# Quantised inverted-bottleneck convolution block followed by a two-layer Mamba block

A Trainium2 kernel in Tile, and a series of changes to it. Each change is traced through the code, then its result is given.

The first phase walks 32 images through expansion, depthwise taps on TensorE or VectorE, squeeze-and-excite gating and projection, and stores the residual sum of each image in `x1d`. The second phase cuts each image into four chunks of 784 columns and runs each chunk through two Mamba layers; one layer of one chunk is a unit, which has 24 scan iterations, and its `prepare` and `finish` steps are placed at fixed iterations through `todo` and `early`. Most matmul results of that phase pass through the two PSUM slots of `pp`, those of `reduce` through a bank of their own, and VectorE runs the scans and shares the elementwise work with GpSimd and ScalarE. `B`, `C`, `delta` and `u` go through DRAM tiles and are fetched back broadcast over partitions. The last phase turns `stats` into a batch norm of `pred` and adds `x1d`; the framework's recorded dependencies and slot releases order the engines throughout.

## The inputs

The reference program's inputs, by name, type and shape:

~~~text
x: float32 [32, 96, 56, 56]
L0_conv_w1: float32 [576, 96, 1, 1]
L0_conv_g1: float32 [576]
L0_conv_b1: float32 [576]
L0_conv_m1: float32 [576]
L0_conv_v1: float32 [576]
L0_conv_w2: float32 [576, 1, 3, 3]
L0_conv_g2: float32 [576]
L0_conv_b2: float32 [576]
L0_conv_m2: float32 [576]
L0_conv_v2: float32 [576]
L0_conv_se_w1: float32 [24, 576, 1, 1]
L0_conv_se_b1: float32 [24]
L0_conv_se_w2: float32 [576, 24, 1, 1]
L0_conv_se_b2: float32 [576]
L0_conv_w3: float32 [96, 576, 1, 1]
L0_conv_g3: float32 [96]
L0_conv_b3: float32 [96]
L0_conv_m3: float32 [96]
L0_conv_v3: float32 [96]
L1_conv_ln_g: float32 [2, 96]
L1_conv_ln_b: float32 [2, 96]
L1_conv_in_w: float32 [2, 96, 384]
L1_conv_conv_w: float32 [2, 192, 4]
L1_conv_conv_b: float32 [2, 192]
L1_conv_xproj_w: float32 [2, 192, 38]
L1_conv_dt_w: float32 [2, 6, 192]
L1_conv_dt_b: float32 [2, 192]
L1_conv_A_log: float32 [2, 192, 16]
L1_conv_Dp: float32 [2, 192]
L1_conv_out_w: float32 [2, 192, 96]
L1_conv_gp_w: float32 [96, 96]
L1_conv_gp_b: float32 [96]
L1_conv_fus_w: float32 [96, 192]
L1_conv_fus_b: float32 [96]
L1_conv_bn_g: float32 [96]
L1_conv_bn_b: float32 [96]
~~~

## The kernel

This version passes the check below.

~~~python
import math
from contextlib import ExitStack
import numpy as np
import concourse.bass as bass
import concourse.tile as tile
from concourse import bass_isa, mybir
from concourse._compat import with_exitstack
from concourse.masks import make_identity
F32 = mybir.dt.float32
AF = mybir.ActivationFunctionType
ALU = mybir.AluOpType
AX = mybir.AxisListType
PSUM = bass.MemoryType.PSUM
DRAM = bass.MemoryType.DRAM
EPS = 1e-5
B, C, H, W = 32, 96, 56, 56
L = H * W
HID, RED = 576, 24
NCT = 5
CTP = [128, 128, 128, 128, 64]
NL, NS, DIN, RANK, KC = 2, 16, 192, 6, 4
LC = 784
HB = LC // 2
LP = 512
NQ = L // LC
RB = HB // W
DG = 8
DB, SN = 32, 4
SG = NS // SN
NB = DIN // 64
NT = 2 * NB * SG
TK = 112
NK = LC // TK
ROUND = 12582912.0
PE_TILES = (0, 1)
FOLD = NCT - 1
SEEN = [(ct, r) for ct in PE_TILES for r in range(4)] + [(ct, 0) for ct in range(NCT) if ct not in PE_TILES]
NSEE = len(SEEN)
G1, B1, M1, V1, G2, B2, M2, V2, SEB2, TAP = 0, 1, 2, 3, 4, 5, 6, 7, 8, 9
NHP = TAP + 9
G3, B3, M3, V3, GPB, FUSB, BNG, BNB, LNG, LNB = 0, 1, 2, 3, 4, 5, 6, 7, 8, 10
NCP = 12
@with_exitstack
def conv_mamba_kernel(ctx, tc, a, out):
    nc = tc.nc
    v, s, g, pe, sp = nc.vector, nc.scalar, nc.gpsimd, nc.tensor, nc.sync
    const = ctx.enter_context(tc.tile_pool(name="const", bufs=1))
    dram = ctx.enter_context(tc.tile_pool(name="dram", bufs=1, space=DRAM))
    def halves(ap):
        return ap.rearrange("p (a l) -> p a l", a=2)
    x1d = [dram.tile([C, L], F32, name=f"x1d{b}", tag=f"x1d{b}") for b in range(B)]
    pred = [dram.tile([C, L], F32, name=f"pred{b}", tag=f"pred{b}") for b in range(B)]
    def load(name, shape):
        t = const.tile(list(shape), F32, name=name, tag=name)
        sp.dma_start(t, a[name])
        return t
    cp = load("cp", [C, NCP])
    epsc = const.tile([128, 1], F32, name="epsc", tag="epsc")
    v.memset(epsc, EPS)
    gpw = load("gpw", [C, C])
    fusw = load("fusw", [C, 2, C])
    g2 = const.tile([C, B], F32, name="g2", tag="g2")
    stats = const.tile([C, B * NQ * 2, 6], F32, name="stats", tag="stats")
    def bn_fold(pool, gam, bet, mean, var, p, n, name):
        inv = pool.tile([p, n], F32, name=f"inv{name}", tag=f"inv{name}")
        sh = pool.tile([p, n], F32, name=f"sh{name}", tag=f"sh{name}")
        s.activation(inv, var, AF.Sqrt, bias=epsc[:p])
        v.reciprocal(inv, inv)
        v.tensor_mul(inv, inv, gam)
        v.tensor_mul(sh, mean, inv)
        v.tensor_sub(sh, bet, sh)
        return inv, sh
    with ExitStack() as ph:
        wts = ph.enter_context(tc.tile_pool(name="l0w", bufs=1))
        small = ph.enter_context(tc.tile_pool(name="l0s", bufs=2))
        xin = ph.enter_context(tc.tile_pool(name="l0x", bufs=3))
        hp3 = ph.enter_context(tc.tile_pool(name="l0hp", bufs=1))
        hid = ph.enter_context(tc.tile_pool(name="l0h", bufs=13))
        xo = ph.enter_context(tc.tile_pool(name="l0o", bufs=2))
        dps = ph.enter_context(tc.tile_pool(name="l0d", bufs=4, space=PSUM))
        mm = ph.enter_context(tc.tile_pool(name="mm", bufs=2, space=PSUM))
        def banks(name):
            return mm.tile([128, 2, 512], F32, name=name, tag="mm")
        def loadw(name, shape):
            t = wts.tile(list(shape), F32, name=name, tag=name)
            sp.dma_start(t, a[name])
            return t
        def wtile(name, shape):
            return wts.tile(list(shape), F32, name=name, tag=name)
        hp = loadw("hp", [128, NCT, NHP])
        w1 = loadw("w1", [C, HID])
        w3 = loadw("w3", [128, NCT, C])
        sew1 = loadw("sew1", [128, NCT, RED])
        sew2 = loadw("sew2", [RED, NCT, 128])
        seb1 = loadw("seb1", [RED, 1])
        def fake_quant(w, p, shape, name):
            mx = small.tile([p, 1], F32, name=f"mx{name}", tag=f"mx{name}", bufs=1)
            sc = small.tile([p, 1], F32, name=f"sc{name}", tag=f"sc{name}", bufs=1)
            rs = small.tile([p, 1], F32, name=f"rs{name}", tag=f"rs{name}", bufs=1)
            q = small.tile([p, *shape], F32, name=f"q{name}", tag=f"q{name}", bufs=1)
            axis = AX.X if len(shape) == 1 else AX.XY
            v.tensor_reduce(mx, w, axis, ALU.max, apply_absolute_value=True)
            g.partition_all_reduce(sc, mx, p, bass_isa.ReduceOp.max)
            v.tensor_scalar(sc, sc, 1.0 / 127.0, None, ALU.mult)
            v.reciprocal(rs, sc)
            v.tensor_scalar(q, w, rs, None, ALU.mult)
            v.tensor_scalar(q, q, ROUND, ROUND, ALU.add, ALU.subtract)
            v.tensor_scalar(q, q, sc, None, ALU.mult)
            v.tensor_sub(q, q, w)
            v.tensor_add(w, w, q)
        fake_quant(w1, C, [HID], "w1")
        fake_quant(hp[:, :, TAP : TAP + 9], 128, [NCT, 9], "w2")
        fake_quant(w3, 128, [NCT, C], "w3")
        inv1, sh1 = bn_fold(wts, hp[:, :, G1], hp[:, :, B1], hp[:, :, M1], hp[:, :, V1], 128, NCT, "1")
        inv2, sh2 = bn_fold(wts, hp[:, :, G2], hp[:, :, B2], hp[:, :, M2], hp[:, :, V2], 128, NCT, "2")
        inv3, sh3 = bn_fold(wts, cp[:, G3 : G3 + 1], cp[:, B3 : B3 + 1], cp[:, M3 : M3 + 1], cp[:, V3 : V3 + 1], C, 1, "3")
        def turned(name, t, shape):
            to = wtile(name, [128, NSEE, *shape])
            for e, (ct, r) in enumerate(SEEN):
                if ct == FOLD:
                    parts = [(slice(h * 64, h * 64 + 64), slice(0, 64)) for h in range(2)]
                elif r == 0:
                    parts = [(slice(0, 128), slice(0, 128))]
                else:
                    parts = [
                        (slice(q * 32, q * 32 + 32), slice((q - r) % 4 * 32, (q - r) % 4 * 32 + 32)) for q in range(4)
                    ]
                for rows, src in parts:
                    sp.dma_start(to[rows, e], t[src, ct])
            return to
        def folded(name, t):
            to = wtile(name, [128, t.shape[-1]])
            for h in range(2):
                sp.dma_start(to[h * 64 : h * 64 + 64], t[:64])
            return to
        finv = folded("finv", inv1[:, FOLD : FOLD + 1])
        fsh = folded("fsh", sh1[:, FOLD : FOLD + 1])
        ftap = folded("ftap", hp[:, FOLD, TAP : TAP + 9])
        tinv = turned("tinv", inv2.unsqueeze(2), [1])
        tsh = turned("tsh", sh2.unsqueeze(2), [1])
        tseb = turned("tseb", hp[:, :, SEB2 : SEB2 + 1], [1])
        tw3 = turned("tw3", w3, [C])
        tsew1 = turned("tsew1", sew1, [RED])
        tsew2 = wtile("tsew2", [RED, NSEE, 128])
        for e, (ct, r) in enumerate(SEEN):
            for q in range(4):
                src = q % 2 * 32 if ct == FOLD else (q - r) % 4 * 32
                v.tensor_copy(tsew2[:, e, q * 32 : q * 32 + 32], sew2[:, ct, src : src + 32])
        eye0 = wtile("eye0", [128, 128])
        make_identity(nc, eye0)
        eye32 = wtile("eye32", [128, 32])
        v.tensor_reduce(eye32, eye0.rearrange("p (g m) -> p m g", m=32), AX.X, ALU.add)
        diag = wtile("diag", [128, len(PE_TILES), 9, 32])
        for n, ct in enumerate(PE_TILES):
            for t in range(9):
                v.tensor_scalar(diag[:, n, t, :], eye32, hp[:, ct, TAP + t : TAP + t + 1], None, ALU.mult)
        NHB = 3
        hpad = []
        for i in range(NHB):
            t = hp3.tile([128, H + 2, W + 2], F32, name=f"hpad{i}", tag=f"hpad{i}")
            v.memset(t, 0.0)
            hpad.append(t)
        hfold = hp3.tile([128, H // 2 + 2, W + 2], F32, name="hfold", tag="hfold")
        v.memset(hfold, 0.0)
        xs, maps, h2s, pools, se = {}, {}, {}, {}, {}
        def load_x(b):
            if b < B:
                xs[b] = xin.tile([C, L], F32, name=f"x{b}", tag="x")
                sp.dma_start(xs[b], a["x"][b])
        def expand(b, ct, qs):
            if not 0 <= b < B:
                return
            p = CTP[ct]
            if qs[0] == 0:
                maps[b, ct] = hpad[len(maps) % NHB]
            hb = maps[b, ct]
            for q in qs:
                ps = banks(f"c1_{b}_{ct}_{q}")
                for k in range(2):
                    c0 = q * LC + k * HB
                    pe.matmul(ps[:p, k, :HB], w1[:, ct * 128 : ct * 128 + p], xs[b][:, c0 : c0 + HB], start=True, stop=True)
                r0 = 1 + q * 2 * RB
                s.activation(
                    hb[:p, r0 : r0 + 2 * RB, 1 : W + 1].rearrange("p (a r) w -> p a r w", a=2),
                    ps[:p, :, :HB].rearrange("p a (r w) -> p a r w", w=W),
                    AF.Silu, bias=sh1[:p, ct : ct + 1], scale=inv1[:p, ct : ct + 1],
                )
        def expand_fold(b):
            if not 0 <= b < B:
                return
            w = w1[:, FOLD * 128 : FOLD * 128 + 64]
            for m in range(2):
                ps = banks(f"cf_{b}_{m}")
                for k in range(2):
                    for h in range(2):
                        c0 = h * 2 * LC + m * LC + k * HB
                        pe.matmul(ps[h * 64 : h * 64 + 64, k, :HB], w, xs[b][:, c0 : c0 + HB], start=True, stop=True)
                r0 = 1 + m * 2 * RB
                s.activation(
                    hfold[:, r0 : r0 + 2 * RB, 1 : W + 1].rearrange("p (a r) w -> p a r w", a=2),
                    ps[:, :, :HB].rearrange("p a (r w) -> p a r w", w=W), AF.Silu, bias=fsh, scale=finv,
                )
            ps = banks(f"ch_{b}")
            for h in range(2):
                r, row = slice(h * 64, h * 64 + 64), H // 2 - h
                pe.matmul(ps[r, 0, :W], w, xs[b][:, row * W : row * W + W], start=True, stop=True)
            for h in range(2):
                r = slice(h * 64, h * 64 + 64)
                s.activation(hfold[r, 0 if h else H // 2 + 1, 1 : W + 1], ps[r, 0, :W], AF.Silu, bias=fsh[r], scale=finv[r])
        def h2(b, ct, half):
            t = h2s[b, ct, half] = hid.tile([128, 4, HB], F32, name=f"h2_{b}_{ct}_{half}", tag="h2")
            return t
        def pooled(b, ct, r, half):
            if b not in pools:
                pools[b] = small.tile([128, 2, NSEE], F32, name=f"pool{b}", tag="pool", bufs=3)
            return pools[b][:, half, SEEN.index((ct, r)) : SEEN.index((ct, r)) + 1]
        def taps_pe(b, ct, half):
            if not 0 <= b < B:
                return
            n, hb = PE_TILES.index(ct), maps[b, ct]
            ps = [dps.tile([128, 512], F32, name=f"dw_{b}_{ct}_{half}_{r}", tag="dw") for r in range(4)]
            for t in range(9):
                dy, dx = divmod(t, 3)
                for r in range(4):
                    r0 = half * (H // 2) + r * RB + dy
                    for gr in range(4):
                        src, to = slice(gr * 32, gr * 32 + 32), (gr + r) % 4 * 32
                        pe.matmul(
                            ps[r][to : to + 32, :HB], diag[src, n, t, :], hb[src, r0 : r0 + RB, dx : dx + W],
                            start=t == 0, stop=t == 8, skip_group_check=True,
                        )
            to = h2(b, ct, half)
            for r in range(4):
                e = SEEN.index((ct, r))
                s.activation(
                    to[:, r, :], ps[r][:, :HB], AF.Silu, bias=tsh[:, e], scale=tinv[:, e], accum_out=pooled(b, ct, r, half)
                )
        def taps_dve(b, ct, half, ts):
            if not 0 <= b < B:
                return
            p, hb = CTP[ct], maps[b, ct]
            if ts[0] == 0:
                h2(b, ct, half)
            acc = h2s[b, ct, half][:p].rearrange("p r (y w) -> p (r y) w", w=W)
            for t in ts:
                dy, dx = divmod(t, 3)
                r0 = half * (H // 2) + dy
                src = hb[:p, r0 : r0 + H // 2, dx : dx + W]
                tap = hp[:p, ct, TAP + t : TAP + t + 1]
                if t == 0:
                    v.tensor_scalar(acc, src, tap, None, ALU.mult)
                else:
                    v.scalar_tensor_tensor(acc, src, tap, acc, ALU.mult, ALU.add)
        def taps_fold(b, ts):
            if not 0 <= b < B:
                return
            if ts[0] == 0:
                h2(b, FOLD, 0)
            acc = h2s[b, FOLD, 0].rearrange("p r (y w) -> p (r y) w", w=W)
            for t in ts:
                dy, dx = divmod(t, 3)
                src, tap = hfold[:, dy : dy + H // 2, dx : dx + W], ftap[:, t : t + 1]
                if t == 0:
                    v.tensor_scalar(acc, src, tap, None, ALU.mult)
                else:
                    v.scalar_tensor_tensor(acc, src, tap, acc, ALU.mult, ALU.add)
        def silu_dve(b, ct, half):
            if not 0 <= b < B:
                return
            e = SEEN.index((ct, 0))
            t = h2s[b, ct, half]
            s.activation(t, t, AF.Silu, bias=tsh[:, e], scale=tinv[:, e], accum_out=pooled(b, ct, 0, half))
        def squeeze(b):
            if not 0 <= b < B:
                return
            d = se[b] = {}
            hsum = d["hsum"] = small.tile([128, NSEE], F32, name=f"hsum{b}", tag="hsum")
            pool = pools.pop(b)
            v.tensor_add(hsum[:, : NSEE - 1], pool[:, 0, : NSEE - 1], pool[:, 1, : NSEE - 1])
            v.tensor_copy(hsum[:, NSEE - 1 :], pool[:, 0, NSEE - 1 :])
        def excite1(b):
            if not 0 <= b < B:
                return
            d = se[b]
            p1 = banks(f"se1_{b}")
            for e in range(NSEE):
                pe.matmul(p1[:RED, 0, 0:1], tsew1[:, e, :], d["hsum"][:, e : e + 1], start=e == 0, stop=e == NSEE - 1)
            s1 = d["s1"] = small.tile([RED, 1], F32, name=f"s1_{b}", tag="s1")
            s.activation(s1, p1[:RED, 0, 0:1], AF.Silu, bias=seb1, scale=1.0 / L)
        def excite2(b):
            if not 0 <= b < B:
                return
            d = se[b]
            p2 = banks(f"se2_{b}")
            for e in range(NSEE):
                pe.matmul(p2[:, 0, e : e + 1], tsew2[:, e, :], d["s1"], start=True, stop=True)
            gate = d["gate"] = small.tile([128, NSEE], F32, name=f"gate{b}", tag="gate")
            v.tensor_add(gate, tseb.rearrange("p e o -> p (e o)"), p2[:, 0, :NSEE])
            s.activation(gate, gate, AF.Sigmoid)
        def gated_w3(b):
            if not 0 <= b < B:
                return
            w3s = se[b]["w3s"] = small.tile([128, NSEE, C], F32, name=f"w3s{b}", tag="w3s", bufs=1)
            v.tensor_mul(w3s, tw3, se[b]["gate"].unsqueeze(2).to_broadcast([128, NSEE, C]))
            se[b]["xsum"] = small.tile([C, NQ], F32, name=f"xsum{b}", tag="xsum")
        def project(b, half):
            if not 0 <= b < B:
                return
            w3s = se[b]["w3s"]
            for q in (2 * half, 2 * half + 1):
                ps = banks(f"c3_{b}_{q}")
                for k in range(2):
                    r = 2 * (q - 2 * half) + k
                    for ct in range(NCT):
                        e = SEEN.index((ct, r if ct in PE_TILES else 0))
                        p = slice(half * 64, half * 64 + 64) if ct == FOLD else slice(0, 128)
                        h = h2s[b, ct, 0 if ct == FOLD else half]
                        pe.matmul(ps[:C, k, :HB], w3s[p, e, :], h[p, r, :], start=ct == 0, stop=ct == NCT - 1)
                x1 = se[b]["x1", q] = xo.tile([C, LC], F32, name=f"x1_{b}_{q}", tag="x1")
                s.activation(halves(x1), ps[:C, :, :HB], AF.Identity, bias=sh3, scale=inv3)
                g.tensor_add(x1, x1, xs[b][:, q * LC : (q + 1) * LC])
                sp.dma_start(x1d[b][:, q * LC : (q + 1) * LC], x1)
        def sum_x(b, half):
            if not 0 <= b < B:
                return
            for q in (2 * half, 2 * half + 1):
                v.tensor_reduce(se[b]["xsum"][:, q : q + 1], se[b].pop(("x1", q)), AX.X, ALU.add)
            if half == 1:
                xm = se[b]["xm"] = small.tile([C, 1], F32, name=f"xmean{b}", tag="xmean")
                v.tensor_reduce(xm, se[b]["xsum"], AX.X, ALU.add)
        def global_branch(b):
            if not 0 <= b < B:
                return
            d = se.pop(b)
            p3 = banks(f"gp_{b}")
            pe.matmul(p3[:C, 0, 0:1], gpw, d["xm"], start=True, stop=True)
            gp = small.tile([C, 1], F32, name=f"gp{b}", tag="gp")
            s.activation(gp, p3[:C, 0, 0:1], AF.Relu, bias=cp[:, GPB : GPB + 1], scale=1.0 / L)
            pe.matmul(p3[:C, 1, 0:1], fusw[:, 1, :], gp, start=True, stop=True)
            s.activation(g2[:, b : b + 1], p3[:C, 1, 0:1], AF.Identity, bias=cp[:, FUSB : FUSB + 1])
            xs.pop(b)
        P0, P1 = PE_TILES
        D0, D1 = (ct for ct in range(NCT) if ct not in PE_TILES and ct != FOLD)
        load_x(0)
        load_x(1)
        with tc.manual_schedule():
            expand(0, D0, range(4))
            expand(0, P0, range(4))
            for b in range(B + 1):
                silu_dve(b - 1, FOLD, 0)
                taps_dve(b, D0, 0, range(3))
                taps_pe(b, P0, 0)
                squeeze(b - 1)
                taps_dve(b, D0, 0, range(3, 5))
                excite1(b - 1)
                taps_pe(b, P0, 1)
                excite2(b - 1)
                taps_dve(b, D0, 0, range(5, 9))
                expand(b, D1, range(4))
                gated_w3(b - 1)
                silu_dve(b, D0, 0)
                taps_dve(b, D0, 1, range(7))
                project(b - 1, 0)
                taps_dve(b, D0, 1, range(7, 9))
                sum_x(b - 1, 0)
                taps_dve(b, D1, 0, range(6))
                silu_dve(b, D0, 1)
                project(b - 1, 1)
                load_x(b + 2)
                expand(b, P1, range(4))
                taps_dve(b, D1, 0, range(6, 9))
                sum_x(b - 1, 1)
                taps_dve(b, D1, 1, range(9))
                silu_dve(b, D1, 0)
                taps_pe(b, P1, 0)
                expand_fold(b)
                global_branch(b - 1)
                taps_pe(b, P1, 1)
                taps_fold(b, range(9))
                silu_dve(b, D1, 1)
                expand(b + 1, D0, range(4))
                expand(b + 1, P0, range(4))
    with ExitStack() as ph:
        wts = ph.enter_context(tc.tile_pool(name="l1w", bufs=1))
        dpool = ph.enter_context(tc.tile_pool(name="l1da", bufs=2, space=PSUM))
        cpool = ph.enter_context(tc.tile_pool(name="l1c", bufs=1, space=PSUM))
        ypool = ph.enter_context(tc.tile_pool(name="l1y", bufs=1, space=PSUM))
        pp = ph.enter_context(tc.tile_pool(name="l1p", bufs=2, space=PSUM))
        udram = ph.enter_context(tc.tile_pool(name="l1u", bufs=3, space=DRAM))
        init = ExitStack()
        once = init.enter_context(tc.tile_pool(name="l1i", bufs=1))
        def loadw(name, shape, pool=wts):
            t = pool.tile(list(shape), F32, name=name, tag=name)
            sp.dma_start(t, a[name])
            return t
        def bank(name):
            return pp.tile([128, 512], F32, name=name, tag="p")
        def wt(shape, tag, bufs, n):
            return work.tile(shape, F32, name=f"{tag}_{n}", tag=tag, bufs=bufs)
        cen = loadw("cen", [C, C])
        mean1 = loadw("mean1", [C, 1])
        inw = loadw("inw", [C, NL, 2 * DIN], once)
        oww = loadw("outw", [C, NL, 2, C], once)
        dpc = loadw("dp", [C, NL, 2, KC + 3], once)
        eye = wts.tile([128, 128], F32, name="eye", tag="eye")
        make_identity(nc, eye)
        rel = wts.tile([128, DB], F32, name="rel", tag="rel")
        v.tensor_reduce(rel, eye.rearrange("p (m s) -> p m s", s=SN), AX.X, ALU.add)
        def pieces():
            for m in range(DIN // DB):
                hc, c0 = divmod(m * DB, C)
                for h in range(2):
                    r0 = h * 64 + m % 2 * DB
                    yield slice(r0, r0 + DB), m // 2, h, slice(c0, c0 + DB), hc
        outw = wts.tile([128, NL, NB, C], F32, name="outw", tag="outwb")
        dp = wts.tile([128, NL, NB, 2], F32, name="dp", tag="dpb")
        for to, k, h, src, hc in pieces():
            sp.dma_start(outw[to, :, k, :], a["outw"][src, :, hc, :])
            sp.dma_start(dp[to, :, k, :], a["dp"][src, :, hc, KC + 1 : KC + 3])
        araw = loadw("acol", [128, NL, NT], once)
        move = once.tile([128, SG, DG, SN], F32, name="move", tag="move")
        v.tensor_copy(move, eye.rearrange("p (j s d) -> p j d s", j=SG, s=SN))
        acol = wts.tile([128, SG, NL, 2 * NB], F32, name="acol", tag="acolb")
        ps = bank("acol")
        for j in range(SG):
            for m in range(DB // DG):
                pe.matmul(
                    ps[m * 32 : m * 32 + 32, j * NL * 2 * NB : (j + 1) * NL * 2 * NB], move[:, j].rearrange("p d s -> p (d s)"),
                    araw[:, :, m :: DB // DG], start=True, stop=True,
                )
        s.activation(acol, ps[:, : SG * NL * 2 * NB].rearrange("p (j i t) -> p j i t", j=SG, i=NL), AF.Exp)
        v.tensor_scalar(acol, acol, -1.0, None, ALU.mult)
        wz = wts.tile([C + 1, NL, DIN], F32, name="wz", tag="wz")
        wx = wts.tile([C + 1, NL, KC, DIN], F32, name="wx", tag="wx")
        lnb = once.tile([C, NL, C + 1], F32, name="lnb", tag="lnb")
        v.memset(lnb, 0.0)
        inx = once.tile([C + 1, NL, DIN], F32, name="inx", tag="inx")
        for i in range(NL):
            v.tensor_copy(lnb[:, i, C : C + 1], cp[:, LNB + i : LNB + i + 1])
            ps = bank(f"lnb_{i}")
            pe.matmul(ps[: C + 1, : 2 * DIN], lnb[:, i, :], inw[:, i, :], start=True, stop=True)
            v.tensor_copy(inx[C : C + 1, i, :], ps[C : C + 1, :DIN])
            v.tensor_copy(wz[C : C + 1, i, :], ps[C : C + 1, DIN : 2 * DIN])
            gain = cp[:, LNG + i : LNG + i + 1]
            v.tensor_scalar(inx[:C, i, :], inw[:, i, :DIN], gain, None, ALU.mult)
            v.tensor_scalar(wz[:C, i, :], inw[:, i, DIN:], gain, None, ALU.mult)
            for h in range(2):
                cols = slice(h * C, h * C + C)
                ps = bank(f"cw_{i}_{h}")
                for o in range(KC + 1):
                    to = ps[: C + 1, o * C : o * C + C]
                    pe.matmul(to, dpc[:, i, h, o : o + 1].to_broadcast([C, C + 1]), eye[:C, :C], start=True, stop=True)
                v.tensor_mul(
                    wx[:, i, :, cols], ps[: C + 1, : KC * C].rearrange("p (o m) -> p o m", o=KC),
                    inx[:, i, cols].unsqueeze(1).to_broadcast([C + 1, KC, C]),
                )
                last_tap = wx[C : C + 1, i, KC - 1, cols]
                v.tensor_add(last_tap, last_tap, ps[C : C + 1, KC * C : KC * C + C])
        wbc = wts.tile([128, NL, NB, 64], F32, name="wbc", tag="wbc")
        g.memset(wbc, 0.0)
        wd = wts.tile([128, NL, NB, 64], F32, name="wd", tag="wd")
        g.memset(wd, 0.0)
        dd = wts.tile([128, NL, NB, 64], F32, name="dd", tag="dd")
        for to, k, h, src, hc in pieces():
            sp.dma_start(wbc[to, :, k, : 2 * NS], a["xpw"][src, :, hc, RANK:])
            sp.dma_start(wbc[to, :, k, 2 * NS : 2 * NS + RANK], a["xpw"][src, :, hc, :RANK])
        for h in range(2):
            for i in range(NL):
                to = wd[h * 64 + 2 * NS : h * 64 + 2 * NS + RANK, i, :, :]
                sp.dma_start(to, a["dtw"][:, i, :].rearrange("r (k m) -> r k m", k=NB))
        outt = once.tile([C, DIN], F32, name="outt", tag="outt")
        for h in range(2):
            ps = bank(f"outt_{h}")
            pe.matmul(ps[:C, :C], oww[:, NL - 1, h, :], eye[:C, :C], start=True, stop=True)
            v.tensor_copy(outt[:, h * C : h * C + C], ps[:C, :C])
        for i in range(NL):
            for k in range(NB):
                for h in range(2):
                    r = slice(h * 64, h * 64 + 64)
                    v.tensor_scalar(dd[r, i, k, :], eye[r, r], dp[r, i, k, 1:2], None, ALU.mult)
        for k in range(NB):
            ps = bank(f"wf_{k}")
            for h in range(2):
                r = slice(h * 64, h * 64 + 64)
                pe.matmul(ps[r, :C], outt[:, k * 64 : k * 64 + 64], fusw[:, 0, :], start=True, stop=True)
            v.tensor_copy(outw[:, NL - 1, k, :], ps[:, :C])
        state = [wts.tile([128, NT], F32, name=f"state{i}", tag=f"state{i}") for i in range(NL)]
        xn = wts.tile([C + 1, KC - 1 + LC], F32, name="xn", tag="xn")
        g.memset(xn[C : C + 1, :], 1.0)
        tails = [wts.tile([C + 1, KC - 1], F32, name=f"tail{i}", tag=f"tail{i}") for i in range(NL)]
        init.close()
        work = ph.enter_context(tc.tile_pool(name="l1", bufs=1))
        MAIN = "natural_log_exp_and_others"
        nch = B * NQ
        units = [(0, 0), (1, 0)]
        for c in range(2, nch):
            units += [(c, 0), (c - 2, 1)]
        units += [(nch - 2, 1), (nch - 1, 1)]
        data = [{} for _ in units]
        seqs = {}
        def through(t, func):
            s.activation(t, t, func)
            s.preload_act_table_set(MAIN)
        both = [slice(h * 64, h * 64 + 64) for h in range(2)]
        def cols(h):
            return slice(h * HB, h * HB + HB)
        def prepare(n):
            c, i = units[n]
            b, q = divmod(c, NQ)
            d = data[n]
            def load():
                if i == 0:
                    seqs[c, 0] = wt([C, LC], "seq0", 3, n)
                    sp.dma_start(seqs[c, 0], x1d[b][:, q * LC : (q + 1) * LC])
            def center(h):
                ps = d["cen", h] = bank(f"cen_{n}_{h}")
                pe.matmul(ps[:C, :HB], cen, seqs[c, i][:, cols(h)], start=True, stop=True)
            def square(h):
                if h == 0:
                    d["xm"] = wt([C, LC], "xm", 1, n)
                    d["sq"] = wt([C, LC], "sq", 1, n)
                s.copy(d["xm"][:, cols(h)], d["cen", h][:C, :HB])
                s.activation(d["sq"][:, cols(h)], d["cen", h][:C, :HB], AF.Square)
            def variance():
                ps = d["var"] = bank(f"var_{n}")
                for k in range(NK):
                    pe.matmul(ps[:TK, k : k + 1], d["sq"][:, k * TK : (k + 1) * TK], mean1, start=True, stop=True)
            def root():
                va = d["va"] = wt([TK, NK], "va", 1, n)
                rs = d["rs"] = wt([TK, NK], "rs", 1, n)
                s.activation(va, d["var"][:TK, :NK], AF.Identity, bias=epsc[:TK])
                s.activation(rs, va, AF.Ln)
                s.activation(rs, rs, AF.Exp, scale=-0.5)
                if q > 0:
                    s.copy(xn[:, : KC - 1], tails[i])
            def newton():
                va, rs = d["va"], d["rs"]
                nw = wt([TK, NK], "nw", 1, n)
                g.tensor_mul(nw, rs, rs)
                g.tensor_mul(nw, nw, va)
                g.tensor_scalar(nw, nw, -0.5, 1.5, ALU.mult, ALU.add)
                g.tensor_mul(rs, rs, nw)
                if q == 0:
                    g.memset(xn[:, : KC - 1], 0.0)
            def spread_root(h):
                ps = d["rstd", h] = bank(f"rstd_{n}_{h}")
                for k in range(NK):
                    lo, hi = max(k * TK, h * HB), min((k + 1) * TK, h * HB + HB)
                    if lo < hi:
                        pe.matmul(
                            ps[:C, lo - h * HB : hi - h * HB], d["rs"][:, k : k + 1].to_broadcast([TK, C]),
                            eye[:TK, lo - k * TK : hi - k * TK], start=True, stop=True,
                        )
            def normalise(h):
                to = xn[:C, KC - 1 + h * HB : KC - 1 + h * HB + HB]
                v.tensor_mul(to, d["xm"][:, cols(h)], d["rstd", h][:C, :HB])
            def trail():
                if q + 1 < NQ:
                    s.copy(tails[i], xn[:, LC:])
            def conv(k, taps):
                if taps[0] == 0:
                    d["xs", k] = bank(f"xs_{n}_{k}")
                for o in taps:
                    for h in range(2):
                        pe.matmul(
                            d["xs", k][h * 64 : h * 64 + 64, :HB], wx[:, i, o, k * 64 : k * 64 + 64],
                            xn[:, o + h * HB : o + h * HB + HB], start=o == 0, stop=o == KC - 1,
                        )
            def keep(tag, bufs, ps, k):
                if k == 0:
                    d[tag] = wt([128, NB, HB], tag, bufs, n)
                if tag == "dl":
                    s.activation(d[tag][:, k, :], d[ps, k][:, :HB], AF.Identity, bias=dp[:, i, k, 0:1])
                else:
                    s.copy(d[tag][:, k, :], d[ps, k][:, :HB])
            def gate(k):
                ps = d["zp", k] = bank(f"z_{n}_{k}")
                for h in range(2):
                    pe.matmul(
                        ps[h * 64 : h * 64 + 64, :HB], wz[:, i, k * 64 : k * 64 + 64],
                        xn[:, KC - 1 + h * HB : KC - 1 + h * HB + HB], start=True, stop=True,
                    )
            def project_bc():
                ps = d["bcp"] = bank(f"bc_{n}")
                for k in range(NB):
                    for r in both:
                        pe.matmul(ps[r, :HB], wbc[r, i, k], d["xc"][r, k, :], start=k == 0, stop=k == NB - 1)
            def store_bc():
                bc = d["bcs"] = wt([128, HB], "bcs", 1, n)
                s.copy(bc, d["bcp"][:, :HB])
                d["bc"] = udram.tile([2 * NS, LC], F32, name=f"bcd_{n}", tag="bcd")
                for h in range(2):
                    sp.dma_start(d["bc"][:, cols(h)], bc[h * 64 : h * 64 + 2 * NS, :])
            def project_dt(k):
                ps = d["dtp", k] = bank(f"dt_{n}_{k}")
                for r in both:
                    pe.matmul(ps[r, :HB], wd[r, i, k, :], d["bcs"][r, :], start=True, stop=True)
            def spread(tag, t):
                to = d[tag] = udram.tile([DIN, LC], F32, name=f"{tag}d_{n}", tag=f"{tag}d")
                for h in range(2):
                    sp.dma_start(to[:, cols(h)].rearrange("(k m) l -> m k l", k=NB), t[h * 64 : h * 64 + 64])
            def softplus():
                through(d["dl"], AF.Softplus)
                spread("delta", d["dl"])
            def input_u():
                u = wt([128, NB, HB], "us", 1, n)
                g.tensor_mul(u, d["dl"], d["xc"])
                spread("u", u)
            late, then = (9, 4) if n in (3, len(units) - 1) else (0, 0)
            steps = [(-4, load)]
            for h in range(2):
                steps += [(-1 + h + late, lambda h=h: center(h)), (-1 + 1 + h + late, lambda h=h: square(h))]
            steps += [(-1 + 2 + late, variance), (-1 + 3 + late, root), (-1 + 4 + late, newton)]
            for h in range(2):
                steps += [(8 + h + then, lambda h=h: spread_root(h)), (11 + then, lambda h=h: normalise(h))]
            steps += [(11 + 3 + then, trail)]
            for k in range(NB):
                t = (12, 14, 16)[k] + then
                steps += [(t, lambda k=k: conv(k, (0, 1))), (t + 1, lambda k=k: conv(k, (2, 3)))]
                steps += [((14, 16, 18)[k] + then, lambda k=k: keep("xc", 3, "xs", k))]
            steps += [(18.5 + then, lambda: through(d["xc"], AF.Silu)), (20 + then, project_bc), (21 + then, store_bc)]
            for k in range(NB):
                steps += [((17, 19, 21)[k] + then, lambda k=k: gate(k)), ((18, 20, 22)[k] + then, lambda k=k: keep("z", 3, "zp", k))]
                steps += [((22, 22, 23)[k] + then, lambda k=k: project_dt(k)), ((23, 23, 24)[k] + then, lambda k=k: keep("dl", 1, "dtp", k))]
            steps += [(26.5 + then, lambda: through(d["z"], AF.Silu)), (34.5 + then, softplus), (35 + then, input_u)]
            return steps
        def finish(n):
            c, i = units[n]
            b, q = divmod(c, NQ)
            d = data[n]
            def project(k):
                if k is None:
                    old = seqs.pop((c, i))
                    through = eye[:C, :C] if i + 1 < NL else fusw[:, 0, :]
                    for h in range(2):
                        d["o", h] = bank(f"o_{n}_{h}")
                        pe.matmul(d["o", h][:C, :HB], through, old[:, cols(h)], start=True, stop=False)
                    return
                for h in range(2):
                    r = slice(h * 64, h * 64 + 64)
                    pe.matmul(d["o", h][:C, :HB], outw[r, i, k, :], d["z"][r, k, :], start=False, stop=k == NB - 1)
            def store(h):
                if i + 1 < NL:
                    if h == 0:
                        seqs[c, i + 1] = wt([C, LC], f"seq{i + 1}", 3, n)
                    s.copy(seqs[c, i + 1][:, cols(h)], d["o", h][:C, :HB])
                    return
                if h == 0:
                    d["pre"] = wt([C, LC], "sq", 1, n)
                s.activation(d["pre"][:, cols(h)], d["o", h][:C, :HB], AF.Identity, bias=g2[:, b : b + 1])
            def count():
                if i + 1 == NL:
                    for h in range(2):
                        v.bn_stats(stats[:, 2 * c + h, :], d["pre"][:, cols(h)])
                    sp.dma_start(pred[b][:, q * LC : (q + 1) * LC], d["pre"])
                data[n] = {}
            return [
                (4, lambda: [project(k) for k in (None, 0, 1)]), (5, lambda: project(2)),
                (6, lambda: store(0)), (7, lambda: store(1)), (19, count),
            ]
        LAG = 5
        def place(t):
            k, r = divmod(t, 2 * SG)
            return k, r // 2, r % 2
        def fetch(at, tags):
            n, t = divmod(at, NT)
            if not 0 <= n < len(units):
                return
            k, j, p = place(t)
            d = data[n]
            for tag in tags:
                if tag in ("delta", "u"):
                    if j == 0:
                        if p == 0:
                            d[tag, k] = wt([128, 2, LC], f"{tag}b", 2, f"{n}_{t}")
                        to = d[tag, k][:, p, :]
                        c0 = DB * (2 * k + p)
                        sp.dma_start(to, d[tag][c0 : c0 + DB, :].unsqueeze(1).to_broadcast([DB, SN, LC]))
                elif k == 0 and p == 0:
                    to = d[tag, j] = wt([128, LC], tag, 4 if tag == "B" else 5, f"{n}_{t}")
                    c0 = "BC".index(tag) * NS + j * SN
                    sp.dma_start(to, d["bc"][c0 : c0 + SN, :].unsqueeze(0).to_broadcast([DB, SN, LC]))
        das, bxs, hhs, hcs, cps, yps = {}, {}, {}, {}, {}, {}
        def decay(at):
            n, t = divmod(at, NT)
            i, d = units[n][1], data[n]
            k, j, p = place(t)
            das[at] = dpool.tile([128, 2 * 512], F32, name=f"da_{at}", tag="da")
            s.activation(das[at][:, :LC], d["delta", k][:, p, :], AF.Exp, scale=acol[:, j, i, 2 * k + p : 2 * k + p + 1])
        def bring(at):
            n, t = divmod(at, NT)
            k, j, p = place(t)
            if p == 1:
                cps[at] = cpool.tile([128, LP], F32, name=f"cp_{at}", tag="cp")
                s.copy(cps[at], data[n]["C", j][:, :LP])
        def beside(x):
            return x.unsqueeze(1).to_broadcast([128, 2, x.shape[-1]])
        def inject(at):
            n, t = divmod(at, NT)
            k, j, p = place(t)
            if p == 0:
                bx = wt([128, 2, LC], "bx", 3, at)
                g.tensor_mul(bx, data[n]["u", k], beside(data[n]["B", j]))
                for p in range(2):
                    bxs[at + p] = bx[:, p, :]
        def scan(at):
            n, t = divmod(at, NT)
            (c, i), d = units[n], data[n]
            k, j, p = place(t)
            if p == 0:
                hhs[at] = wt([128, 2, LC], "hh", 3, at)
                hcs[at] = wt([128, 2, LC], "hc", 4, at)
            v.tensor_tensor_scan(
                hhs[at - p][:, p, :], das.pop(at)[:, :LC], bxs.pop(at), state[i][:, t : t + 1] if c % NQ else 0.0,
                ALU.mult, ALU.add,
            )
        def product(at):
            if place(at % NT)[2] == 1:
                v.tensor_mul(hcs[at - 1][:, :, :LP], hhs[at - 1][:, :, :LP], beside(cps.pop(at)))
        def rest(at):
            n, t = divmod(at, NT)
            k, j, p = place(t)
            if p == 1:
                g.tensor_mul(hcs[at - 1][:, :, LP:], hhs[at - 1][:, :, LP:], beside(data[n]["C", j][:, LP:]))
        def save(at):
            n, t = divmod(at, NT)
            c, i = units[n]
            p = place(t)[2]
            hh = hhs[at - p] if p == 0 else hhs.pop(at - p)
            if c % NQ + 1 < NQ:
                s.copy(state[i][:, t : t + 1], hh[:, p, LC - 1 :])
        def reduce(at):
            n, t = divmod(at, NT)
            i, d = units[n][1], data[n]
            k, j, p = place(t)
            if p == 0:
                return
            if j == 0:
                yps[k] = ypool.tile([128, 512], F32, name=f"y_{n}_{k}", tag="y")
                for r in both:
                    pe.matmul(yps[k][r, :HB], dd[r, i, k, :], d["xc"][r, k, :], start=True, stop=False, skip_group_check=True)
            hc = hcs.pop(at - 1)
            for h in range(2):
                for p in range(2):
                    r0 = h * 64 + p * DB
                    pe.matmul(
                        yps[k][r0 : r0 + DB, :HB], rel, hc[:, p, h * HB : h * HB + HB],
                        start=False, stop=j == SG - 1, skip_group_check=True,
                    )
        def gated(at):
            n, t = divmod(at, NT)
            k, j, p = place(t)
            if j == SG - 1 and p == 1:
                d = data[n]
                v.tensor_mul(d["z"][:, k, :], d["z"][:, k, :], yps.pop(k)[:, :HB])
        total = len(units) * NT
        todo, early = {}, {}
        for n in reversed(range(len(units))):
            for t, step in prepare(n):
                (todo if t % 1 == 0 else early).setdefault((n - 2) * NT + math.ceil(t), []).append(step)
            for t, step in finish(n):
                todo.setdefault((n + 1) * NT + t, []).append(step)
        s.preload_act_table_set(MAIN)
        with tc.manual_schedule():
            for at in range(min(todo), total + NT):
                if 0 <= at + 4 < total:
                    inject(at + 4)
                if 0 <= at + 1 < total:
                    decay(at + 1)
                if 0 <= at < total:
                    bring(at)
                for step in early.get(at, ()):
                    step()
                if 0 <= at - LAG - 1 < total:
                    gated(at - LAG - 1)
                if 0 <= at < total:
                    scan(at)
                if 0 <= at - 1 < total:
                    product(at - 1)
                if 0 <= at - 2 < total:
                    save(at - 2)
                if 0 <= at < total:
                    rest(at)
                if 0 <= at - LAG < total:
                    reduce(at - LAG)
                for step in todo.get(at, ()):
                    step()
                fetch(at + 8, ("delta", "C"))
                fetch(at + 9, ("u", "B"))
    with ExitStack() as ph:
        last = ph.enter_context(tc.tile_pool(name="last", bufs=3))
        one = ph.enter_context(tc.tile_pool(name="last1", bufs=1))
        mv = one.tile([C, 2], F32, name="mv", tag="mv")
        v.bn_aggr(mv, stats.rearrange("p n k -> p (n k)"))
        inv, sh = bn_fold(one, cp[:, BNG : BNG + 1], cp[:, BNB : BNB + 1], mv[:, 0:1], mv[:, 1:2], C, 1, "bn")
        for b in range(B):
            pre = last.tile([C, L], F32, name=f"lp{b}", tag="lp")
            res = last.tile([C, L], F32, name=f"lr{b}", tag="lr")
            sp.dma_start(pre, pred[b])
            sp.dma_start(res, x1d[b])
            s.activation(pre, pre, AF.Identity, bias=sh, scale=inv)
            v.tensor_add(res, res, pre)
            sp.dma_start(out[b], res)
def _layout(inp):
    f = {k: np.asarray(x) for k, x in inp.items()}
    l0 = {k[len("L0_conv_"):]: x for k, x in f.items() if k.startswith("L0_conv_")}
    l1 = {k[len("L1_conv_"):]: x for k, x in f.items() if k.startswith("L1_conv_")}
    def tiles(x):
        x = x.reshape(HID, -1)
        x = np.concatenate([x, np.zeros((NCT * 128 - HID, x.shape[1]), x.dtype)])
        return x.reshape(NCT, 128, -1).transpose(1, 0, 2)
    hidden = ["g1", "b1", "m1", "v1", "g2", "b2", "m2", "v2", "se_b2", "w2"]
    chans = [l0[k] for k in ("g3", "b3", "m3", "v3")] + [l1[k] for k in ("gp_b", "fus_b", "bn_g", "bn_b")]
    din = np.concatenate([l1["conv_w"]] + [l1[k][:, :, None] for k in ("conv_b", "dt_b", "Dp")], axis=2)
    at = np.arange(128)
    sel = np.zeros((C, NT // 2, 128), np.float32)
    for j in range(NT // 2):
        sel[DG * j + at % DG, j, at] = 1.0
    arrays = {
        "x": f["x"].reshape(B, C, L),
        "hp": np.concatenate([tiles(l0[k]) for k in hidden], axis=2),
        "w1": l0["w1"].reshape(HID, C).T,
        "w3": tiles(l0["w3"].reshape(C, HID).T),
        "sew1": tiles(l0["se_w1"].reshape(RED, HID).T),
        "sew2": tiles(l0["se_w2"]).transpose(2, 1, 0),
        "seb1": l0["se_b1"][:, None],
        "cp": np.concatenate([np.stack(chans, axis=1), l1["ln_g"].T, l1["ln_b"].T], axis=1),
        "gpw": l1["gp_w"].T,
        "fusw": l1["fus_w"].reshape(C, 2, C).transpose(2, 1, 0),
        "inw": l1["in_w"].transpose(1, 0, 2),
        "xpw": l1["xproj_w"].reshape(NL, 2, C, -1).transpose(2, 0, 1, 3),
        "dtw": l1["dt_w"].transpose(1, 0, 2),
        "outw": l1["out_w"].reshape(NL, 2, C, C).transpose(2, 0, 1, 3),
        "dp": din.reshape(NL, 2, C, -1).transpose(2, 0, 1, 3),
        "acol": l1["A_log"].reshape(NL, NT, DG, NS).transpose(3, 2, 0, 1).reshape(128, NL, NT),
        "cen": np.eye(C, dtype=np.float32) - np.float32(1.0 / C),
        "mean1": np.full((C, 1), 1.0 / C, np.float32),
        "eyek": np.eye(TK, dtype=np.float32),
        "sel": sel,
        "rel": sel.transpose(2, 1, 0),
    }
    return {k: np.ascontiguousarray(x) for k, x in arrays.items()}
def kernel(**inputs):
    import concourse.bacc as _bacc
    from concourse.bass_utils import run_bass_kernel_spmd as _run
    nc = _bacc.Bacc("TRN2", target_bir_lowering=False, num_devices=1)
    arrays, aps = {}, {}
    for name, x in _layout(inputs).items():
        arrays[f"in_{name}_dram"] = x
        aps[name] = nc.dram_tensor(f"in_{name}_dram", x.shape, mybir.dt.from_np(x.dtype), kind="ExternalInput").ap()
    out = nc.dram_tensor("out_0_dram", (B, C, L), F32, kind="ExternalOutput").ap()
    with tile.TileContext(nc) as tc:
        conv_mamba_kernel(tc, aps, out)
    r = _run(nc, [arrays], core_ids=[0])
    return r.results[0]["out_0_dram"].reshape(B, C, H, W)
~~~

## The check

Each version is built for the chip and then run in the instruction-level simulator with its race detector on. The run must end, and the outputs must be finite and agree with the reference within bounds. A version can fail by a data race (a PSUM bank conflict among them), a semaphore race, a deadlock, NaN or inf, wrong values, a read of memory that it has not written, or a refusal by the build. The simulator fills memory that was never written with NaN and refuses most reads of bytes that still belong to an earlier tile. Tile gives a tile its slot at its first write; tiles of one tag take their slots in the order in which the code first writes them, while other ready work may be reordered; a deadlock over slots is found when the kernel is built.

## Change 1, to the kernel above

~~~diff
--- before.py
+++ after.py
@@ -795,12 +795,9 @@
         inv, sh = bn_fold(one, cp[:, BNG : BNG + 1], cp[:, BNB : BNB + 1], mv[:, 0:1], mv[:, 1:2], C, 1, "bn")
         for b in range(B):
             pre = last.tile([C, L], F32, name=f"lp{b}", tag="lp")
-            res = last.tile([C, L], F32, name=f"lr{b}", tag="lr")
             sp.dma_start(pre, pred[b])
-            sp.dma_start(res, x1d[b])
             s.activation(pre, pre, AF.Identity, bias=sh, scale=inv)
-            v.tensor_add(res, res, pre)
-            sp.dma_start(out[b], res)
+            g.dma_start(out[b], pre, accum_op=ALU.add, max_dma_last_dim=4 * L // 2)
 def _layout(inp):
     f = {k: np.asarray(x) for k, x in inp.items()}
     l0 = {k[len("L0_conv_"):]: x for k, x in f.items() if k.startswith("L0_conv_")}
~~~

The last phase drops the res tile and its add on VectorE, and instead adds pre into out[b] by an accumulating DMA from GpSimd with max_dma_last_dim set. Two things are to be checked: whether the split that max_dma_last_dim sets names every element of out[b] exactly once, and whether out[b] holds the values of x1d[b] when the accumulating DMA reads it.

`L` is 3136, so a row of `pre` is 12,544 bytes of F32. `max_dma_last_dim=4 * L // 2` is 6,272 bytes, or 1,568 elements, so each of the 96 rows splits into columns 0 to 1567 and columns 1568 to 3135. No element is named twice and none is missed, so the split holds.

`project` stores its result with `sp.dma_start(x1d[b][:, q * LC : (q + 1) * LC], x1)`, and `x1d` is a list of tiles from the pool `dram`. `out` is a different tensor, made in `kernel` with `kind="ExternalOutput"`. The lines that took `x1d[b]` into `res` and `res` into `out[b]` are the ones removed, so the accumulating DMA is the first access to `out[b]`.

That DMA reads its destination before it adds, and the bytes there are still the NaN fill. NaN plus `pre` is NaN in all 32 × 96 × 3136 elements. Even over zeros the term from `x1d` would be missing.

Verdict: it produces NaN or inf.

Result: the version produced NaN or inf.

~~~text
output 0 (32, 96, 56, 56): relative error nan (under 2e-2 is asked for); farthest at (0, 0, 0, 0): nan for -2.284273147583008; 9633792 of 9633792 elements are not finite
~~~

## Change 2, to the kernel above

~~~diff
--- before.py
+++ after.py
@@ -795,12 +795,9 @@
         inv, sh = bn_fold(one, cp[:, BNG : BNG + 1], cp[:, BNB : BNB + 1], mv[:, 0:1], mv[:, 1:2], C, 1, "bn")
         for b in range(B):
             pre = last.tile([C, L], F32, name=f"lp{b}", tag="lp")
-            res = last.tile([C, L], F32, name=f"lr{b}", tag="lr")
             sp.dma_start(pre, pred[b])
-            sp.dma_start(res, x1d[b])
             s.activation(pre, pre, AF.Identity, bias=sh, scale=inv)
-            v.tensor_add(res, res, pre)
-            sp.dma_start(out[b], res)
+            g.dma_start(out[b], pre, accum_op=ALU.add)
 def _layout(inp):
     f = {k: np.asarray(x) for k, x in inp.items()}
     l0 = {k[len("L0_conv_"):]: x for k, x in f.items() if k.startswith("L0_conv_")}
~~~

The last phase removes the res tile, its load from x1d[b] and the VectorE add, and sends pre to out[b] by an accumulating GpSimd DMA. Two things are to be checked: whether out[b] already contains the x1d[b] values when that DMA adds to it, and whether each pre tile stays unchanged until the DMA has read it.

`project` stores `x1` into `x1d[b]`, a tile of the pool `dram`, while `out` is a separate `ExternalOutput` tensor. With `sp.dma_start(out[b], res)` removed, the accumulating DMA is the first access to `out[b]`, so it would add to unwritten bytes. That is a fault in the values, and it would show only when the simulator runs.

`pre` has three slots of tag `lp`. `sp.dma_start(pre, pred[b])` of a later image takes a slot only after the GpSimd DMA has read the earlier tile, so the source stays unchanged.

What decides comes sooner. `g.dma_start(out[b], pre, accum_op=ALU.add)` sets no limit on the length of a piece. One row of `pre` is `L` = 56 × 56 = 3136 contiguous F32 elements, which go as one descriptor. The Trainium skill, page "DMA: Bandwidth & Descriptors", gives the inline unit that adds streams a maximum of 2048 elements on trn2. 3136 exceeds it by 1088. The line is traced while the kernel is being built, at `b` = 0, so the build refuses it before any value exists.

Verdict: the build refuses it.

Result: the version was refused by the build.

~~~text
AssertionError: dma_start(accum_op=add): each DMA descriptor would accumulate 3136 source elements, over the DGE compute engine's limit of 2048 (NEURON_ISA_TPB_DMA_MAX_CCE_ELEMENT); on TRN2 such a descriptor aborts, hangs or returns wrong sums. Pass max_dma_last_dim=8192 (bytes) or smaller to split the rows.
  line 850, in kernel: conv_mamba_kernel(tc, aps, out)
  line 800, in conv_mamba_kernel: g.dma_start(out[b], pre, accum_op=ALU.add)
~~~

## Change 3, to the kernel above

~~~diff
--- before.py
+++ after.py
@@ -628,17 +628,16 @@
             c, i = units[n]
             b, q = divmod(c, NQ)
             d = data[n]
-            def project(k):
-                if k is None:
-                    old = seqs.pop((c, i))
-                    through = eye[:C, :C] if i + 1 < NL else fusw[:, 0, :]
+            def project():
+                old = seqs.pop((c, i))
+                through = eye[:C, :C] if i + 1 < NL else fusw[:, 0, :]
+                for h in range(2):
+                    d["o", h] = bank(f"o_{n}_{h}")
+                    pe.matmul(d["o", h][:C, :HB], through, old[:, cols(h)], start=True, stop=False)
+                for k in range(NB):
                     for h in range(2):
-                        d["o", h] = bank(f"o_{n}_{h}")
-                        pe.matmul(d["o", h][:C, :HB], through, old[:, cols(h)], start=True, stop=False)
-                    return
-                for h in range(2):
-                    r = slice(h * 64, h * 64 + 64)
-                    pe.matmul(d["o", h][:C, :HB], outw[r, i, k, :], d["z"][r, k, :], start=False, stop=k == NB - 1)
+                        r = slice(h * 64, h * 64 + 64)
+                        pe.matmul(d["o", h][:C, :HB], outw[r, i, k, :], d["z"][r, k, :], start=False, stop=k == NB - 1)
             def store(h):
                 if i + 1 < NL:
                     if h == 0:
@@ -655,10 +654,9 @@
                     sp.dma_start(pred[b][:, q * LC : (q + 1) * LC], d["pre"])
                 data[n] = {}
             return [
-                (4, lambda: [project(k) for k in (None, 0, 1)]), (5, lambda: project(2)),
-                (6, lambda: store(0)), (7, lambda: store(1)), (19, count),
+                (6, project), (7, lambda: store(0)), (8, lambda: store(1)), (19, count),
             ]
-        LAG = 5
+        LAG = 4
         def place(t):
             k, r = divmod(t, 2 * SG)
             return k, r // 2, r % 2
~~~

finish gathers all output-projection matmuls into one project step at 6, moves both store steps one later, and LAG falls from 5 to 4. Two things are to be checked: whether gated has written the last d["z"] slice before project reads it, and whether the o banks are released by store in time for the spread_root and center banks that follow in pp.

`NT` is 24, and the last slice of `d["z"]` belongs to scan 23 of unit `n`. With `LAG` at 4, `reduce` handles that scan at 24n + 27, and `gated(at - LAG - 1)` runs at 24n + 28, which is 24(n + 1) + 4. `project` stands at 24(n + 1) + 6, so its matmuls are traced after the VectorE write and carry an edge on it. The shorter lag still suits `reduce`: `rest` writes `hc` at t, `product` at t + 1, `reduce` reads at t + 4. The single `y` slot is read by `gated` at 8k + 12 and next written at 8k + 13.

`root` releases the `var` bank at 2, so the two `o` banks find both `pp` slots free at 6. `store(0)` frees one at 7, which `spread_root(0)` takes at 8. `store(1)` frees the other at 8, which `spread_root(1)` takes at 9. In unit 3 and the last unit, `late` puts `center(0)` at 8 and `center(1)` at 9. Each reads only the half that `store` wrote one iteration earlier, and takes the bank which that `store` released.

Verdict: it passes the check.

Result: the version passed the check.

## Change 4, to the kernel above

~~~diff
--- before.py
+++ after.py
@@ -603,9 +603,14 @@
                 through(d["dl"], AF.Softplus)
                 spread("delta", d["dl"])
             def input_u():
-                u = wt([128, NB, HB], "us", 1, n)
-                g.tensor_mul(u, d["dl"], d["xc"])
-                spread("u", u)
+                d["us"] = wt([128, NB, HB], "us", 1, n)
+                g.tensor_mul(d["us"][:, 1:], d["dl"][:, 1:], d["xc"][:, 1:])
+            def bring_x():
+                d["up"] = bank(f"up_{n}")
+                s.copy(d["up"][:, :HB], d["xc"][:, 0])
+            def input_u0():
+                v.tensor_mul(d["us"][:, 0], d["dl"][:, 0], d["up"][:, :HB])
+                spread("u", d["us"])
             late, then = (9, 4) if n in (3, len(units) - 1) else (0, 0)
             steps = [(-4, load)]
             for h in range(2):
@@ -623,6 +628,7 @@
                 steps += [((17, 19, 21)[k] + then, lambda k=k: gate(k)), ((18, 20, 22)[k] + then, lambda k=k: keep("z", 3, "zp", k))]
                 steps += [((22, 22, 23)[k] + then, lambda k=k: project_dt(k)), ((23, 23, 24)[k] + then, lambda k=k: keep("dl", 1, "dtp", k))]
             steps += [(26.5 + then, lambda: through(d["z"], AF.Silu)), (34.5 + then, softplus), (35 + then, input_u)]
+            steps += [(36 + then, bring_x), (36 + then, input_u0)]
             return steps
         def finish(n):
             c, i = units[n]
@@ -785,10 +791,10 @@
                     reduce(at - LAG)
                 for step in todo.get(at, ()):
                     step()
-                fetch(at + 8, ("delta", "C"))
-                fetch(at + 9, ("u", "B"))
+                fetch(at + 8, ("delta", "u", "C"))
+                fetch(at + 9, ("B",))
     with ExitStack() as ph:
-        last = ph.enter_context(tc.tile_pool(name="last", bufs=3))
+        last = ph.enter_context(tc.tile_pool(name="last", bufs=6))
         one = ph.enter_context(tc.tile_pool(name="last1", bufs=1))
         mv = one.tile([C, 2], F32, name="mv", tag="mv")
         v.bn_aggr(mv, stats.rearrange("p n k -> p (n k)"))
~~~

input_u now covers slices 1 and up, slice 0 goes through a PSUM copy by bring_x and a VectorE product in input_u0, u is fetched one iteration later, and the last pool has six buffers. Two things are to be checked: whether input_u0 has spread d["us"] before fetch reads d["u"], and whether the up bank fits the order in which pp slots are taken and released.

`input_u` writes slices 1 and 2 of `d["us"]` on GpSimd at step 35, and `input_u0` writes slice 0 on VectorE at 36, then calls `spread("u", d["us"])`. `fetch(at + 8, ("delta", "u", "C"))` reaches scan 0 of unit `n` at iteration 24n − 8, which is step 40 of that unit's `prepare`. In the two units with `then` = 4, `input_u0` also stands at 40, but the loop over `todo` precedes `fetch` in the iteration. `inject(at + 4)` uses the data from step 44 on.

Step 36 of one unit is step 12 of the next. By then `normalise` at 11 has read both `rstd` banks, so both `pp` slots are free: `conv(0, ...)` takes one for `xs` and `bring_x` takes the other for `up`. `input_u0` reads `up` in the same iteration, and its other input `dl` is in SBUF. The slot is free again before the next `xs` bank at 14. Where the next unit is unit 3 or the last one, `normalise` stands at 15: `spread_root(0)` takes one slot at 12, `up` the other, and `spread_root(1)` at 13 comes after `input_u0`. Unit 3's own `up` falls at step 16 of unit 4, where `keep` has just emptied the `xs` bank of slice 1, and `gate(0)` at 17 comes after `input_u0`. Nothing that `input_u0` waits for needs a later bank. The `last` pool holds 2 tags × 6 × 12,544 bytes, 147 KiB per partition, after the earlier phases' pools have closed.

Verdict: it passes the check.

Result: the version passed the check.

## Change 5, on top of change 4

~~~diff
--- before.py
+++ after.py
@@ -527,7 +527,7 @@
                     pe.matmul(ps[:TK, k : k + 1], d["sq"][:, k * TK : (k + 1) * TK], mean1, start=True, stop=True)
             def root():
                 va = d["va"] = wt([TK, NK], "va", 1, n)
-                rs = d["rs"] = wt([TK, NK], "rs", 1, n)
+                rs = d["rs"] = d["var"][:TK, 16 : 16 + NK]
                 s.activation(va, d["var"][:TK, :NK], AF.Identity, bias=epsc[:TK])
                 s.activation(rs, va, AF.Ln)
                 s.activation(rs, rs, AF.Exp, scale=-0.5)
@@ -628,7 +628,6 @@
                 steps += [((17, 19, 21)[k] + then, lambda k=k: gate(k)), ((18, 20, 22)[k] + then, lambda k=k: keep("z", 3, "zp", k))]
                 steps += [((22, 22, 23)[k] + then, lambda k=k: project_dt(k)), ((23, 23, 24)[k] + then, lambda k=k: keep("dl", 1, "dtp", k))]
             steps += [(26.5 + then, lambda: through(d["z"], AF.Silu)), (34.5 + then, softplus), (35 + then, input_u)]
-            steps += [(36 + then, bring_x), (36 + then, input_u0)]
             return steps
         def finish(n):
             c, i = units[n]
@@ -794,7 +793,7 @@
                 fetch(at + 8, ("delta", "u", "C"))
                 fetch(at + 9, ("B",))
     with ExitStack() as ph:
-        last = ph.enter_context(tc.tile_pool(name="last", bufs=6))
+        last = ph.enter_context(tc.tile_pool(name="last", bufs=3))
         one = ph.enter_context(tc.tile_pool(name="last1", bufs=1))
         mv = one.tile([C, 2], F32, name="mv", tag="mv")
         v.bn_aggr(mv, stats.rearrange("p n k -> p (n k)"))
~~~

root places rs in a slice of the var bank, the steps calling bring_x and input_u0 leave the schedule, and the last pool returns to three buffers. Two things are to be checked: whether every newton instruction that touches rs runs on an engine with access to PSUM, and whether d["us"] is completed and spread into d["u"] before fetch uses it.

`root` sets `rs = d["rs"] = d["var"][:TK, 16 : 16 + NK]`, a slice of a PSUM bank. In the version it starts from, `newton` works on `rs` with GpSimd, and the diff leaves those lines as they are. The first is `g.tensor_mul(nw, rs, rs)`, whose two tensor inputs are now both that PSUM slice. The Trainium skill, page "PSUM — Partial Sum Buffer", gives GpSimd no access to PSUM, and lets even VectorE take at most one tensor input from it. This line breaks both limits, and the build refuses it while tracing `newton` for unit 0, at iteration −48 + 3 = −45.

The second place holds another fault. `input_u` fills only `d["us"][:, 1:]`, while slice 0 and `spread("u", d["us"])` are in `input_u0`, which no longer stands in `steps`. `d["u"]` is then never set, and `fetch(at + 8, ("delta", "u", "C"))` would look it up for unit 0 at iteration −8. That is 37 iterations after the `newton` line, so the PSUM operands are met first. The smaller `last` pool is not reached.

Verdict: the build refuses it.

Result: the version was refused by the build.

~~~text
AssertionError: tensor_tensor: in0 and in1 cannot both be in PSUM; an instruction reads at most one non-scalar input from PSUM (copy one to SBUF first)
  line 858, in kernel: conv_mamba_kernel(tc, aps, out)
  line 792, in conv_mamba_kernel: step()
  line 539, in newton: g.tensor_mul(nw, rs, rs)
~~~
